# Attention pipeline rescheduled one slot deeper, with the decay weights moved to the scalar engine and input loading given a separate semaphore

A Trainium2 kernel in raw Bass, reviewed for correctness before it was run.

## The reference

~~~python
import numpy as np
import jax
import jax.numpy as jnp
def _softmax(x, axis=-1):
    return jax.nn.softmax(x, axis=axis)
def _gelu(x):
    return jax.nn.gelu(x, approximate=True)
def _silu(x):
    return jax.nn.silu(x)
def _sigmoid(x):
    return jax.nn.sigmoid(x)
def _layernorm(x, axis=-1, eps=1e-05):
    m = jnp.mean(x, axis=axis, keepdims=True)
    v = jnp.var(x, axis=axis, keepdims=True)
    return (x - m) / jnp.sqrt(v + eps)
def _scatter_add(tgt, idx, src, axis=0):
    return tgt.at[idx].add(src)
def _segment_sum(src, seg, n):
    return jax.ops.segment_sum(src, seg, n)
kernel_name = 'mk_prb_d1_jaxref_r8_cf0fcd'
def setup_inputs(seed: int=0):
    np.random.seed(seed)
    _w = jnp.asarray
    def _L0_attn_setup():
        import jax, jax.numpy as jnp
        import numpy as np
        N_HEAD = 16
        NEG_INF = jnp.finfo(jnp.float32).min
        key = jax.random.key(seed)
        k1, k2, k3, k4 = jax.random.split(key, 4)
        B, T, C = (4, 256, 128)
        x = jax.random.normal(k1, (B, T, C), dtype=jnp.float32)
        w_attn = jax.random.normal(k2, (C, 3 * C), dtype=jnp.float32) * C ** (-0.5)
        w_proj = jax.random.normal(k3, (C, C), dtype=jnp.float32) * C ** (-0.5)
        decay_raw = jax.random.normal(k4, (N_HEAD,), dtype=jnp.float32)
        return {'x': x, 'w_attn': w_attn, 'w_proj': w_proj, 'decay_raw': decay_raw}
    _L0_attn_in = _L0_attn_setup()
    def _L0_ffn_setup():
        import jax, jax.numpy as jnp
        import numpy as np
        B, T, D = (2, 256, 128)
        E, DFF, TOPK = (8, 512, 2)
        TEMPERATURE = 1.0
        key = jax.random.key(seed)
        k_x, k_w1, k_w2, k_r = jax.random.split(key, 4)
        x = jax.random.normal(k_x, (B, T, D), dtype=jnp.float32)
        W1 = jax.random.normal(k_w1, (E, DFF, D), dtype=jnp.float32) * 0.02
        W2 = jax.random.normal(k_w2, (E, D, DFF), dtype=jnp.float32) * 0.02
        Wr = jax.random.normal(k_r, (E, D), dtype=jnp.float32) * 0.02
        return {'x': x, 'W1': W1, 'W2': W2, 'Wr': Wr}
    _L0_ffn_in = _L0_ffn_setup()
    _d = {'L0_attn_x': _L0_attn_in['x'], 'L0_attn_w_attn': _L0_attn_in['w_attn'], 'L0_attn_w_proj': _L0_attn_in['w_proj'], 'L0_attn_decay_raw': _L0_attn_in['decay_raw'], 'L0_ffn_W1': _L0_ffn_in['W1'], 'L0_ffn_W2': _L0_ffn_in['W2'], 'L0_ffn_Wr': _L0_ffn_in['Wr']}
    _x0 = _d['L0_attn_x']
    _d['L0_attn_x'] = jax.random.normal(jax.random.fold_in(jax.random.key(seed), 1), (8, 512, 128), dtype=_x0.dtype)
    del _x0
    return _d
def reference(L0_attn_x, L0_attn_w_attn, L0_attn_w_proj, L0_attn_decay_raw, L0_ffn_W1, L0_ffn_W2, L0_ffn_Wr):
    def _L0_attn_ref(x, w_attn, w_proj, decay_raw):
        import jax, jax.numpy as jnp
        import numpy as np
        N_HEAD = 16
        NEG_INF = jnp.finfo(jnp.float32).min
        B, T, C = x.shape
        H = N_HEAD
        D = C // H
        qkv = x @ w_attn
        q, k, v = jnp.split(qkv, 3, axis=-1)
        q = q.reshape(B, T, H, D).transpose(0, 2, 1, 3)
        k = k.reshape(B, T, H, D).transpose(0, 2, 1, 3)
        v = v.reshape(B, T, H, D).transpose(0, 2, 1, 3)
        idx = jnp.arange(T)
        causal = jnp.where(idx[None, :] > idx[:, None], NEG_INF, 0.0).astype(jnp.float32)
        decay = jax.nn.softplus(decay_raw)
        dist = jnp.maximum(idx[:, None] - idx[None, :], 0).astype(jnp.float32)
        log1p_dist = jnp.log1p(dist)
        logw = -jnp.log1p(decay[:, None, None] * log1p_dist)
        attn_mask = causal[None, :, :] + logw
        scores = jnp.einsum('bhqd,bhkd->bhqk', q, k) * (1.0 / jnp.sqrt(jnp.float32(D)))
        scores = scores + attn_mask[None]
        att = jax.nn.softmax(scores, axis=-1)
        y = jnp.einsum('bhqk,bhkd->bhqd', att, v)
        y = y.transpose(0, 2, 1, 3).reshape(B, T, C)
        return y @ w_proj
    def _L0_ffn_ref(x, W1, W2, Wr):
        import jax, jax.numpy as jnp
        import numpy as np
        B, T, D = (2, 256, 128)
        E, DFF, TOPK = (8, 512, 2)
        TEMPERATURE = 1.0
        logits = jnp.einsum('btd,ed->bte', x, Wr)
        probs = jax.nn.softmax(logits / TEMPERATURE, axis=-1)
        topk_vals, topk_idx = jax.lax.top_k(probs, TOPK)
        router_weights = topk_vals / topk_vals.sum(-1, keepdims=True)
        one_hot = jax.nn.one_hot(topk_idx, E, dtype=x.dtype)
        gate = jnp.einsum('btk,btke->bte', router_weights, one_hot)
        h = jax.nn.silu(jnp.einsum('btd,efd->btef', x, W1))
        y = jnp.einsum('btef,edf->bted', h, W2)
        out = jnp.einsum('bte,bted->btd', gate, y)
        return out
    x = L0_attn_x
    xn = _layernorm(x, axis=-1)
    x = x + _L0_attn_ref(xn, L0_attn_w_attn, L0_attn_w_proj, L0_attn_decay_raw) + _L0_ffn_ref(xn, L0_ffn_W1, L0_ffn_W2, L0_ffn_Wr)
    return x
_drawn_inputs = setup_inputs
def setup_inputs(seed=0):
    import zlib
    import numpy as np
    out = dict(_drawn_inputs(seed))
    spreads = {}
    factors = {}
    for name, (base, spread) in spreads.items():
        noise = np.random.default_rng([zlib.crc32(name.encode()), seed]).standard_normal(out[name].shape)
        drawn = base * np.exp(spread * noise) if base else spread * noise
        out[name] = jnp.asarray(drawn.astype(out[name].dtype))
    for name, factor in factors.items():
        out[name] = (out[name] * factor).astype(out[name].dtype)
    return out
~~~

## The kernel before

This version passed the check below.

~~~python
from contextlib import ExitStack
import concourse.bass as bass
from concourse import mybir
F32 = mybir.dt.float32
F32R = mybir.dt.float32r
BF16 = mybir.dt.bfloat16
ALU = mybir.AluOpType
ACT = mybir.ActivationFunctionType
AX = mybir.AxisListType
P = 128
BATCH, SEQ, C = 8, 512, 128
HEADS = 16
HD = C // HEADS
QUADS = 4
QROWS = P // QUADS
GROUPS = HEADS // QUADS
NGROUP = BATCH * GROUPS
TILES = SEQ // P
NTILE = BATCH * TILES
EXPERTS, DFF = 8, 512
FT = DFF // P
EPS = 1e-5
SCALE = float(HD) ** -0.5
NEG = -3.0e38
ROW_HI, ROW_LO, ROW_HI2 = 8, 16, 24
P1_UNITS = 10
P2_UNITS = 5
DVE_UNITS = (4,)
POOL_UNITS = (0, 1, 2, 3)
P1_ALL, P2_ALL = P1_UNITS * NGROUP, P2_UNITS * NGROUP
H_UNITS = 2 * EXPERTS
GAP_STEP = 12
LOOP_FIRST, LOOP_SLOTS, LOOP_TIMES = 3, 8, 3
LAST_SLOT = NGROUP + 3
def slot_steps(n):
    steps = []
    def step(kind, index, limit, *more):
        if 0 <= index < limit:
            steps.append((kind, index - n, *more))
    def per_batch(kind, phase):
        if (n - phase) % GROUPS == 0:
            b = (n - phase) // GROUPS
            if 0 <= b < BATCH and not (kind in ("LN1", "LN2", "XT", "V", "LG") and b == 0):
                steps.append((kind, b * GROUPS - n))
    step("HL", n - 1, NGROUP)
    step("P1", n, NGROUP, 0, 2)
    step("MT", n - 1, NGROUP)
    per_batch("LN1", -3)
    step("Q", n + 1, NGROUP)
    step("P1", n, NGROUP, 2, 4)
    step("P2", n - 1, NGROUP, 0)
    step("K", n + 1, NGROUP)
    step("P1", n, NGROUP, 4, 6)
    step("P2", n - 1, NGROUP, 1)
    step("PV", n - 2, NGROUP, 0)
    step("NT", n - 3, NGROUP)
    per_batch("LN2", -2)
    step("P1", n, NGROUP, 6, 8)
    step("P2", n - 1, NGROUP, 2)
    step("PV", n - 2, NGROUP, 1)
    per_batch("XT", -2)
    per_batch("V", -1)
    per_batch("YT", 6)
    step("P1", n, NGROUP, 8, 10)
    step("P2", n - 1, NGROUP, 3)
    step("PV", n - 2, NGROUP, 2)
    per_batch("LG", -1)
    per_batch("PJ", 6)
    step("P2", n - 1, NGROUP, 4)
    step("PV", n - 2, NGROUP, 3)
    return steps
PROLOGUE = [("LN1", 0), ("LN2", 0), ("XT", 0), ("V", 0), ("LG", 0), ("Q", 0), ("K", 0)]
MISC_KINDS = ("XT", "V", "LG", "Q", "K", "MT", "NT", "YT", "PJ")
def misc_uses():
    uses = {}
    for kind, d in PROLOGUE:
        if kind in MISC_KINDS:
            uses[kind, d] = len(uses)
    for n in range(LAST_SLOT):
        for kind, d, *_ in slot_steps(n):
            if kind in MISC_KINDS:
                uses[kind, n + d] = len(uses)
    return uses
MISC = misc_uses()
MISC_PERIOD = MISC["MT", 8 + 8] - MISC["MT", 8]
class At:
    def __init__(self, i, c):
        if isinstance(i, int):
            self.i, self.c, self.looped = 0, LOOP_SLOTS * i + c, False
        else:
            self.i, self.c, self.looped = i, c, True
    def groups(self, per, more=0):
        k = per * self.c + more
        return self.i * (per * LOOP_SLOTS) + k if self.looped else k
    def batches(self, per, more=0):
        k = per * (self.c // GROUPS) + more
        return self.i * (per * LOOP_SLOTS // GROUPS) + k if self.looped else k
    def misc(self, kind, more=0):
        k = MISC[kind, self.c] + more
        return self.i * MISC_PERIOD + k if self.looped else k
    def first(self):
        return not self.looped and self.c == 0
    @property
    def g(self):
        return self.c % GROUPS
    def ring(self, size):
        return self.c % size
    @property
    def parity(self):
        return self.c // GROUPS % 2
def run_slots(eng, steps):
    def slot(i, c, n):
        for kind, d, *more in slot_steps(n):
            if kind in steps:
                steps[kind](At(i, c + d), *more)
    for kind, d in PROLOGUE:
        if kind in steps:
            steps[kind](At(0, d))
    for n in range(LOOP_FIRST):
        slot(0, n, n)
    with eng.Fori(0, LOOP_TIMES) as i:
        for c in range(LOOP_FIRST, LOOP_FIRST + LOOP_SLOTS):
            slot(i, c, c)
    done = LOOP_FIRST + LOOP_SLOTS * LOOP_TIMES
    for n in range(done, LAST_SLOT):
        slot(0, n, n)
def build(nc, x_in, w_attn, w_proj, decay_raw, w1t, w2t, wrt, out):
    with ExitStack() as ctx:
        def sb(name, shape, dt=F32):
            return ctx.enter_context(nc.sbuf_tensor(name, shape, dt))
        def sem(name):
            return ctx.enter_context(nc.semaphore(name))
        ps1 = ctx.enter_context(nc.psum_tensor("ps1", [P, 2, 512], F32))
        ps2 = ctx.enter_context(nc.psum_tensor("ps2", [P, 2, 2, 512], F32))
        psO = ctx.enter_context(nc.psum_tensor("psO", [P, 512], F32))
        psM = ctx.enter_context(nc.psum_tensor("psM", [P, 512], F32))
        ident = sb("ident", [P, P])
        ident_bf = sb("ident_bf", [P, P], BF16)
        mask_q = sb("mask_q", [P, P], BF16)
        mask_k = sb("mask_k", [P, P], BF16)
        lo_row_q = sb("lo_row_q", [P, 1])
        lo_row_k = sb("lo_row_k", [P, 1])
        one_row_k = sb("one_row_k", [P, 1])
        minus_half = sb("minus_half", [P, TILES])
        w_qkv = sb("w_qkv", [P, 3 * C])
        wq_rows = sb("wq_rows", [P, GROUPS, P])
        wk_rows = sb("wk_rows", [P, GROUPS, P])
        wo = sb("wo", [P, C])
        wr = sb("wr", [P, EXPERTS])
        decay = sb("decay", [P, HEADS])
        decay_in = sb("decay_in", [P, HEADS])
        dec_neg = sb("dec_neg", [P, HEADS])
        dec_abs = sb("dec_abs", [P, HEADS])
        dec_exp = sb("dec_exp", [P, HEADS])
        dec_log = sb("dec_log", [P, HEADS])
        wdist = sb("wdist", [P, HEADS, SEQ])
        w1 = wdist[:, HEADS // 2:, :].rearrange("p h s -> p (h s)")
        w2 = wdist[:, 0:HEADS // 2, :].rearrange("p h s -> p (h s)").rearrange("p (f c) -> p f c", c=C)
        x_all = sb("x_all", [P, NTILE, C])
        xt_all = sb("xt_all", [P, BATCH * SEQ])
        logits = sb("logits", [P, NTILE * EXPERTS])
        stats = sb("stats", [P, TILES, 6])
        mean = sb("mean", [P, 2, TILES])
        between = sb("between", [P, 2, TILES])
        var_eps = sb("var_eps", [P, 2, TILES])
        rstd = sb("rstd", [P, 2, TILES])
        xn = sb("xn", [P, 2, TILES, C])
        xt = sb("xt", [P, 2, SEQ])
        values = sb("values", [P, 2, TILES, HEADS, QROWS])
        y = sb("y", [P, 2, TILES, C])
        yt = sb("yt", [P, SEQ])
        q_rows = sb("q_rows", [P, 4, SEQ], F32R)
        k_rows = sb("k_rows", [P, 2, SEQ], F32R)
        k_heads = [sb(f"k_heads{r}", [P, QUADS, SEQ], F32R) for r in range(4)]
        hi_part = sb("hi_part", [P, SEQ])
        neg_max = sb("neg_max", [P, 2, TILES, QUADS])
        max_cols = sb("max_cols", [P, 2, TILES, QUADS, QROWS])
        probs = sb("probs", [P, 2, P2_UNITS, 1024])
        hidden = probs[:, :, 0:2, :]
        o_rows = sb("o_rows", [P, 2, SEQ])
        rden = sb("rden", [P, TILES, QUADS])
        dist = sb("dist", [P, SEQ])
        log_dist = sb("log_dist", [P, SEQ])
        masked = sb("masked", [P, NTILE, EXPERTS])
        pick1 = sb("pick1", [P, NTILE, EXPERTS])
        pick2 = sb("pick2", [P, NTILE, EXPERTS])
        gates = sb("gates", [P, NTILE, EXPERTS])
        rank = sb("rank", [P, EXPERTS])
        top1 = sb("top1", [P, NTILE])
        top2 = sb("top2", [P, NTILE])
        best = sb("best", [P, NTILE])
        gap_exp = sb("gap_exp", [P, NTILE])
        gate1 = sb("gate1", [P, NTILE])
        gate2 = sb("gate2", [P, NTILE])
        consts_dma = sem("consts_dma")
        x_loaded = sem("x_loaded")
        zeroed = sem("zeroed")
        pool_consts = sem("pool_consts")
        w_rows_ready = sem("w_rows_ready")
        wdist_ready = sem("wdist_ready")
        stats_ready = sem("stats_ready")
        var_ready = sem("var_ready")
        rstd_ready = sem("rstd_ready")
        xn_ready = sem("xn_ready")
        misc_full = sem("misc_full")
        misc_free = sem("misc_free")
        hi_ready = sem("hi_ready")
        k_loaded = sem("k_loaded")
        p1_full = sem("p1_full")
        p1_free = sem("p1_free")
        max_hi = sem("max_hi")
        max_ready = sem("max_ready")
        p2_full = sem("p2_full")
        exp_ready = sem("exp_ready")
        pool_probs = sem("pool_probs")
        dve_probs = sem("dve_probs")
        pv_full = sem("pv_full")
        o_ready = sem("o_ready")
        den_ready = sem("den_ready")
        xt_stored = sem("xt_stored")
        gates_step = sem("gates_step")
        gates_ready = sem("gates_ready")
        out_stored = sem("out_stored")
        experts_dma = sem("experts_dma")
        ident_ready = sem("ident_ready")
        row_masks = sem("row_masks")
        row_masks_step = sem("row_masks_step")
        gap_ready = sem("gap_ready")
        dve_init = sem("dve_init")
        act_init = sem("act_init")
        def unit_heads(w):
            return range(QUADS) if w == 4 else range(2 * (w % 2), 2 * (w % 2) + 2)
        def apply_decay(eng, at, w):
            heads = unit_heads(w)
            unit = probs[:, at.ring(2), w, :].rearrange("p (h k) -> p h k", h=len(heads))
            weights = wdist[:, at.g * QUADS + heads[0]:at.g * QUADS + heads[-1] + 1, :]
            parts = [(0, 384), (384, 512)] if w in (2, 3) else [(0, 1024 // len(heads))]
            for a, b in parts:
                last = eng.tensor_tensor(unit[:, :, a:b], unit[:, :, a:b], weights[:, :, 0:b - a], ALU.mult)
            return last
        N_POOL_CONSTS = 4
        with nc.Block() as block:
            @block.sync
            def _(sp):
                def x_rows(b):
                    return x_in[b].rearrange("(t p) c -> p t c", p=P)
                sp.dma_start(x_all[:, 0:TILES, :], x_rows(0)).then_inc(x_loaded, 16)
                sp.dma_start(w_qkv[:], w_attn).then_inc(consts_dma, 16)
                sp.dma_start(wr[:], wrt).then_inc(consts_dma, 16)
                sp.dma_start(decay_in[:], decay_raw.rearrange("(a h) -> a h", a=1).broadcast_to([P, HEADS])
                             ).then_inc(consts_dma, 16)
                sp.dma_start(wo[:], w_proj).then_inc(consts_dma, 16)
                sp.dma_start(x_all[:, TILES:, :], x_in[1:].rearrange("b (t p) c -> p (b t) c", p=P)
                             ).then_inc(x_loaded, 16)
                sp.wait_ge(zeroed, 4)
                def k_step(at):
                    sp.wait_ge(misc_free, at.misc("K", 1))
                    for quad in range(QUADS):
                        rows = slice(quad * QROWS, (quad + 1) * QROWS)
                        sp.dma_start(k_heads[at.ring(4)][rows, quad, :].bitcast(F32),
                                     k_rows[rows, at.ring(2), :].bitcast(F32)).then_inc(k_loaded, 16)
                def xt_step(at):
                    sp.wait_ge(misc_free, at.misc("XT", 1))
                    sp.dma_start(xt_all[:, bass.ds(at.batches(SEQ), SEQ)],
                                 xt[:, at.parity, :]).then_inc(xt_stored, 16)
                run_slots(sp, {"K": k_step, "XT": xt_step})
                sp.wait_ge(pool_probs, len(POOL_UNITS) * NGROUP)
                sp.wait_ge(dve_probs, NGROUP)
                sp.dma_start(w1, w1t).then_inc(experts_dma, 16)
                sp.dma_start(w2, w2t.rearrange("e (f p) c -> p (e f) c", p=P)).then_inc(experts_dma, 16)
                with sp.Fori(0, BATCH) as b:
                    sp.wait_ge(p1_free, P1_ALL + EXPERTS * b + EXPERTS)
                    sp.dma_start(out[bass.ds(b, 1)].rearrange("b (t p) c -> p (b t) c", p=P),
                                 x_all[:, bass.ds(b * TILES, TILES), :]).then_inc(out_stored, 16)
                sp.wait_ge(out_stored, 16 * BATCH)
                sp.wait_ge(xt_stored, 16 * BATCH)
            @block.gpsimd
            def _(pool):
                nc.gpsimd.memset(ident[:], 1.0).then_inc(pool_consts, 1)
                nc.gpsimd.memset(mask_q[:], 0.0).then_inc(pool_consts, 1)
                nc.gpsimd.memset(mask_k[:], 0.0).then_inc(pool_consts, 1)
                nc.gpsimd.memset(minus_half[:], -0.5).then_inc(pool_consts, 1)
                pool.wait_ge(pool_consts, 4)
                nc.gpsimd.affine_select(out=ident[:], in_=ident[:], compare_op=ALU.is_equal, fill=0.0, base=0,
                                        pattern=[[-1, P]], channel_multiplier=1).then_inc(ident_ready, 1)
                nc.gpsimd.affine_select(out=mask_q[:], in_=mask_q[:], compare_op=ALU.is_ge, fill=NEG, base=0,
                                        pattern=[[-1, P]], channel_multiplier=1).then_inc(ident_ready, 1)
                nc.gpsimd.affine_select(out=mask_k[:], in_=mask_k[:], compare_op=ALU.is_ge, fill=NEG, base=0,
                                        pattern=[[1, P]], channel_multiplier=-1).then_inc(ident_ready, 1)
                nc.gpsimd.iota(dist[:], pattern=[[1, SEQ]], base=0, channel_multiplier=-1,
                               allow_small_or_imprecise_dtypes=True).then_inc(ident_ready, 1)
                nc.gpsimd.iota(rank[:], pattern=[[-1, EXPERTS]], base=EXPERTS, channel_multiplier=0,
                               allow_small_or_imprecise_dtypes=True).then_inc(ident_ready, 1)
                pool.wait_ge(ident_ready, 1)
                nc.gpsimd.tensor_copy(ident_bf[:], ident[:]).then_inc(ident_ready, 1)
                for t in k_heads:
                    nc.gpsimd.memset(t[:].bitcast(F32), 0.0).then_inc(zeroed, 1)
                def ln1_step(at):
                    pool.wait_ge(var_ready, at.batches(3, 3))
                    nc.gpsimd.tensor_tensor(rstd[:, at.parity, :], var_eps[:, at.parity, :], minus_half[:],
                                            ALU.pow).then_inc(rstd_ready, 1)
                def p2_step(at, w):
                    if w not in POOL_UNITS:
                        return
                    if at.first() and w == 0:
                        pool.wait_ge(wdist_ready, 1)
                    pool.wait_ge(exp_ready, at.groups(P2_UNITS, w + 1))
                    apply_decay(nc.gpsimd, at, w).then_inc(pool_probs, 1)
                run_slots(pool, {"LN1": ln1_step, "P2": p2_step})
            @block.scalar
            def _(act):
                act.wait_ge(dve_init, 2)
                nc.scalar.activation(dec_exp[:], dec_abs[:], ACT.Exp, scale=-1.0).then_inc(act_init, 1)
                act.wait_ge(act_init, 1)
                nc.scalar.activation(dec_log[:], dec_exp[:], ACT.Ln, bias=1.0).then_inc(act_init, 1)
                act.wait_ge(dve_init, 3)
                nc.scalar.activation(log_dist[:], dist[:], ACT.Ln, bias=1.0).then_inc(act_init, 1)
                act.wait_ge(row_masks, 2)
                def hi_step(kind, rows, number):
                    def step(at):
                        act.wait_ge(misc_full, at.misc(kind, 1))
                        nc.scalar.activation(hi_part[:].bitcast(F32R), psM[:], ACT.Copy,
                                             scale=rows[:, 0:1]).then_inc(hi_ready, 1)
                    return step
                def xt_step(at):
                    act.wait_ge(misc_full, at.misc("XT", 1))
                    if not at.looped and at.c < 8:
                        pass
                    else:
                        act.wait_ge(xt_stored, at.batches(16, -16))
                    nc.scalar.activation(xt[:, at.parity, :], psM[:], ACT.Copy).then_inc(misc_free, 1)
                def v_step(at):
                    act.wait_ge(misc_full, at.misc("V", 1))
                    nc.scalar.activation(values[:, at.parity, :, :, 0:HD],
                                         psM[:].rearrange("p (t h d) -> p t h d", t=TILES, h=HEADS),
                                         ACT.Copy).then_inc(misc_free, 1)
                def lg_step(at):
                    act.wait_ge(misc_full, at.misc("LG", 1))
                    n = TILES * EXPERTS
                    nc.scalar.activation(logits[:, bass.ds(at.batches(n), n)], psM[:, 0:n],
                                         ACT.Copy).then_inc(misc_free, 1)
                def p2_step(at, w):
                    act.wait_ge(p2_full, at.groups(P2_UNITS, w + 1))
                    nc.scalar.activation(probs[:, at.ring(2), w, :],
                                         ps2[:, (at.c * P2_UNITS + w) % 2].rearrange("p a b -> p (a b)"),
                                         ACT.Exp).then_inc(exp_ready, 1)
                def pv_step(at, chunk):
                    if chunk == 3:
                        act.wait_ge(pv_full, at.groups(1, 1))
                        nc.scalar.activation(o_rows[:, at.ring(2), :], psO[:], ACT.Copy).then_inc(o_ready, 1)
                def yt_step(at):
                    act.wait_ge(misc_full, at.misc("YT", 1))
                    nc.scalar.activation(yt[:], psM[:], ACT.Copy).then_inc(misc_free, 1)
                run_slots(act, {"Q": hi_step("Q", lo_row_q, 1), "K": hi_step("K", lo_row_k, 2), "XT": xt_step,
                                "V": v_step, "LG": lg_step, "P2": p2_step, "PV": pv_step, "YT": yt_step})
                act.wait_ge(gates_step, GAP_STEP)
                nc.scalar.activation(gap_exp[:], gap_exp[:], ACT.Exp).then_inc(gap_ready, 1)
                with act.Fori(0, BATCH) as b:
                    for u in range(H_UNITS):
                        act.wait_ge(p2_full, P2_ALL + H_UNITS * b + u + 1)
                        e = u // 2
                        nc.scalar.activation(hidden[:, e % 2, u % 2, :],
                                             ps2[:, u % 2].rearrange("p a b -> p (a b)"),
                                             ACT.Silu).then_inc(exp_ready, 1)
            @block.vector
            def _(dve):
                nc.vector.memset(values[:], 0.0).then_inc(dve_init, 1)
                dve.wait_ge(consts_dma, 16 * 4)
                nc.vector.tensor_scalar(dec_neg[:], decay_in[:], -1.0, None, ALU.mult).then_inc(row_masks_step, 1)
                dve.wait_ge(row_masks_step, 1)
                nc.vector.tensor_tensor(dec_abs[:], decay_in[:], dec_neg[:], ALU.max).then_inc(dve_init, 1)
                dve.wait_ge(ident_ready, 6)
                nc.vector.tensor_scalar(dist[:], dist[:], 0.0, None, ALU.max).then_inc(dve_init, 1)
                cols = ident[:].rearrange("p (q r) -> p q r", q=QUADS)
                for t, a, b in ((lo_row_q, ROW_LO, ROW_HI2), (lo_row_k, ROW_HI2, QROWS), (one_row_k, 0, 2)):
                    nc.vector.tensor_reduce(t[:], cols[:, :, a:b], AX.XY, ALU.add).then_inc(row_masks, 1)
                nc.vector.memset(wq_rows[:], 0.0).then_inc(row_masks_step, 1)
                nc.vector.memset(wk_rows[:], 0.0).then_inc(row_masks_step, 1)
                nc.vector.memset(max_cols[:], 0.0).then_inc(row_masks_step, 1)
                dve.wait_ge(dve_init, 1)
                nc.vector.memset(values[:, :, :, :, HD:HD + 1], 1.0).then_inc(row_masks_step, 1)
                dve.wait_ge(row_masks_step, 5)
                for first in (ROW_HI, ROW_LO, ROW_HI2):
                    for t, w, scale in ((wq_rows, 0, SCALE), (wk_rows, C, 1.0)):
                        nc.vector.tensor_scalar(
                            t[:].rearrange("p g (q r) -> p (g q) r", q=QUADS)[:, :, first:first + HD],
                            w_qkv[:, w:w + C].rearrange("p (h d) -> p h d", h=HEADS),
                            scale, None, ALU.mult).then_inc(w_rows_ready, 1)
                def decay_weights():
                    dve.wait_ge(act_init, 2)
                    nc.vector.scalar_tensor_tensor(out=decay[:], in0=decay_in[:], scalar=0.0, in1=dec_log[:],
                                                   op0=ALU.max, op1=ALU.add).then_inc(row_masks_step, 1)
                    dve.wait_ge(row_masks_step, 6)
                    dve.wait_ge(act_init, 3)
                    for h in range(HEADS):
                        nc.vector.tensor_scalar(wdist[:, h, :], log_dist[:], decay[:, h:h + 1], 1.0,
                                                ALU.mult, ALU.add).then_inc(row_masks_step, 1)
                    dve.wait_ge(row_masks_step, 6 + HEADS)
                    nc.vector.reciprocal(wdist[:], wdist[:]).then_inc(wdist_ready, 1)
                def ln1_step(at):
                    dve.wait_ge(x_loaded, 16 if at.first() else 32)
                    for t in range(TILES):
                        last = nc.vector.bn_stats(stats[:, t, :], x_all[:, bass.ds(at.batches(TILES, t), 1), :]
                                                  .rearrange("p a c -> p (a c)"))
                    last.then_inc(stats_ready, 1)
                    dve.wait_ge(stats_ready, at.batches(1, 1))
                    r = at.parity
                    even, odd = stats[:, :, 0:3], stats[:, :, 3:6]
                    v = nc.vector
                    v.tensor_tensor(mean[:, r, :], even[:, :, 1], odd[:, :, 1], ALU.add)
                    v.tensor_tensor(between[:, r, :], even[:, :, 1], odd[:, :, 1], ALU.subtract)
                    v.tensor_tensor(var_eps[:, r, :], even[:, :, 2], odd[:, :, 2], ALU.add).then_inc(var_ready, 1)
                    dve.wait_ge(var_ready, at.batches(3, 1))
                    v.tensor_scalar(mean[:, r, :], mean[:, r, :], 0.5, None, ALU.mult)
                    v.tensor_tensor(between[:, r, :], between[:, r, :], between[:, r, :], ALU.mult)
                    v.tensor_scalar(var_eps[:, r, :], var_eps[:, r, :], 1.0 / C, EPS, ALU.mult,
                                    ALU.add).then_inc(var_ready, 1)
                    dve.wait_ge(var_ready, at.batches(3, 2))
                    v.scalar_tensor_tensor(out=var_eps[:, r, :], in0=between[:, r, :], scalar=0.25,
                                           in1=var_eps[:, r, :], op0=ALU.mult,
                                           op1=ALU.add).then_inc(var_ready, 1)
                def ln2_step(at):
                    dve.wait_ge(rstd_ready, at.batches(1, 1))
                    for t in range(TILES):
                        last = nc.vector.tensor_scalar(
                            xn[:, at.parity, t, :],
                            x_all[:, bass.ds(at.batches(TILES, t), 1), :].rearrange("p a c -> p (a c)"),
                            mean[:, at.parity, t:t + 1], rstd[:, at.parity, t:t + 1], ALU.subtract, ALU.mult)
                    last.then_inc(xn_ready, 1)
                def q_step(at):
                    dve.wait_ge(hi_ready, at.groups(2, 1))
                    nc.vector.tensor_tensor(q_rows[:, at.ring(4), :], psM[:], hi_part[:],
                                            ALU.subtract).then_inc(misc_free, 1)
                def k_step(at):
                    dve.wait_ge(hi_ready, at.groups(2, 2))
                    nc.vector.scalar_tensor_tensor(out=k_rows[:, at.ring(2), :], in0=psM[:],
                                                   scalar=one_row_k[:, 0:1], in1=hi_part[:], op0=ALU.add,
                                                   op1=ALU.subtract).then_inc(misc_free, 1)
                def p1_step(at, u0, u1):
                    for u in range(u0, u1):
                        bank = ps1[:, u % 2]
                        r = at.ring(2)
                        dve.wait_ge(p1_full, at.groups(P1_UNITS, u + 1))
                        pair, v = u // 5, u % 5
                        if v < 2:
                            todo = [(bank[:, 0:512], neg_max[:, r, 3, 2 * pair + v:2 * pair + v + 1])]
                        elif v < 4:
                            q = 2 * pair + v - 2
                            todo = [(bank[:, 0:384], neg_max[:, r, 2, q:q + 1]),
                                    (bank[:, 384:512], neg_max[:, r, 0, q:q + 1])]
                        else:
                            todo = [(bank.rearrange("p (h k) -> p h k", h=2),
                                     neg_max[:, r, 1, 2 * pair:2 * pair + 2])]
                        for src, dst in todo:
                            last = nc.vector.tensor_reduce(dst, src, AX.X, ALU.max, negate=True)
                        last.then_inc(p1_free, 1)
                def hl_step(at):
                    dve.wait_ge(p1_free, at.groups(P1_UNITS, P1_UNITS))
                    r = at.ring(2)
                    hi = max_cols[:, r, :, :, 0]
                    nc.vector.tensor_copy(hi.bitcast(F32R), neg_max[:, r]).then_inc(max_hi, 1)
                    dve.wait_ge(max_hi, at.groups(1, 1))
                    nc.vector.tensor_tensor(max_cols[:, r, :, :, 1], neg_max[:, r], hi,
                                            ALU.subtract).then_inc(max_ready, 1)
                def mt_step(at):
                    dve.wait_ge(misc_full, at.misc("MT", 1))
                    q = q_rows[:, at.ring(4), :]
                    nc.vector.tensor_tensor(q, psM[:], q.bitcast(F32), ALU.add).then_inc(misc_free, 1)
                def p2_step(at, w):
                    if w == 4:
                        dve.wait_ge(exp_ready, at.groups(P2_UNITS, 5))
                        apply_decay(nc.vector, at, 4).then_inc(dve_probs, 1)
                def nt_step(at):
                    dve.wait_ge(misc_full, at.misc("NT", 1))
                    o = psM[:].rearrange("p (t q r) -> p t q r", t=TILES, q=QUADS)
                    nc.vector.reciprocal(rden[:], o[:, :, :, HD]).then_inc(den_ready, 1)
                    dve.wait_ge(den_ready, at.groups(1, 1))
                    c0 = at.g * QUADS * HD
                    nc.vector.tensor_tensor(
                        y[:, at.parity, :, c0:c0 + QUADS * HD].rearrange("p t (q d) -> p t q d", q=QUADS),
                        o[:, :, :, 0:HD],
                        rden[:].rearrange("p t (q a) -> p t q a", a=1).broadcast_to([P, TILES, QUADS, HD]),
                        ALU.mult).then_inc(misc_free, 1)
                def pj_step(at):
                    dve.wait_ge(misc_full, at.misc("PJ", 1))
                    x = x_all[:, bass.ds(at.batches(TILES), TILES), :]
                    nc.vector.tensor_tensor(x, psM[:].rearrange("p (t c) -> p t c", t=TILES), x,
                                            ALU.add).then_inc(misc_free, 1)
                def q_step_and_weights(at):
                    q_step(at)
                    if at.first():
                        decay_weights()
                run_slots(dve, {"LN1": ln1_step, "LN2": ln2_step, "Q": q_step_and_weights, "K": k_step,
                                "P1": p1_step, "HL": hl_step, "MT": mt_step, "P2": p2_step, "NT": nt_step,
                                "PJ": pj_step})
                done = [0]
                def step(instruction):
                    done[0] += 1
                    instruction.then_inc(gates_step, 1)
                    dve.wait_ge(gates_step, done[0])
                v = nc.vector
                lg = logits[:].rearrange("p (t e) -> p t e", e=EXPERTS)
                def wide(t):
                    return t[:].rearrange("p (t a) -> p t a", a=1).broadcast_to([P, NTILE, EXPERTS])
                ranks = rank[:].rearrange("p (a e) -> p a e", a=1).broadcast_to([P, NTILE, EXPERTS])
                dve.wait_ge(misc_free, len(MISC))
                def first_of_best(src, top, pick):
                    step(v.tensor_reduce(top[:], src, AX.X, ALU.max))
                    step(v.tensor_tensor(pick[:], src, wide(top), ALU.is_equal))
                    step(v.tensor_tensor(pick[:], pick[:], ranks, ALU.mult))
                    step(v.tensor_reduce(best[:], pick[:], AX.X, ALU.max))
                    step(v.tensor_tensor(pick[:], pick[:], wide(best), ALU.is_equal))
                first_of_best(lg, top1, pick1)
                step(v.scalar_tensor_tensor(out=masked[:], in0=pick1[:], scalar=NEG, in1=lg,
                                            op0=ALU.mult, op1=ALU.add))
                first_of_best(masked[:], top2, pick2)
                step(v.tensor_tensor(gap_exp[:], top2[:], top1[:], ALU.subtract))
                assert done[0] == GAP_STEP
                dve.wait_ge(gap_ready, 1)
                step(v.tensor_scalar(gate1[:], gap_exp[:], 1.0, None, ALU.add))
                step(v.reciprocal(gate1[:], gate1[:]))
                step(v.tensor_tensor(gate2[:], gate1[:], gap_exp[:], ALU.mult))
                step(v.tensor_tensor(pick1[:], pick1[:], wide(gate1), ALU.mult))
                step(v.tensor_tensor(pick2[:], pick2[:], wide(gate2), ALU.mult))
                step(v.tensor_tensor(gates[:], pick1[:], pick2[:], ALU.add))
                with dve.Fori(0, BATCH) as b:
                    for e in range(EXPERTS):
                        dve.wait_ge(p1_full, P1_ALL + EXPERTS * b + e + 1)
                        dve.wait_ge(p1_free, P1_ALL + EXPERTS * b + e)
                        for t in range(TILES):
                            x = x_all[:, bass.ds(b * TILES + t, 1), :].rearrange("p a c -> p (a c)")
                            gate = gates[:, bass.ds(b * TILES + t, 1), e]
                            last = v.scalar_tensor_tensor(out=x, in0=ps1[:, e % 2, t * C:(t + 1) * C],
                                                          scalar=gate, in1=x, op0=ALU.mult, op1=ALU.add)
                        last.then_inc(p1_free, 1)
            @block.tensor
            def _(pe):
                pe.wait_ge(ident_ready, 6)
                pe.wait_ge(w_rows_ready, 6)
                mm = nc.tensor.matmul
                def misc_use(at, kind):
                    if MISC[kind, at.c] or at.looped:
                        pe.wait_ge(misc_free, at.misc(kind))
                def transposes(src):
                    for t in range(TILES):
                        last = nc.tensor.transpose(psM[:, t * P:(t + 1) * P], src(t), ident[:])
                    last.then_inc(misc_full, 1)
                def xt_step(at):
                    misc_use(at, "XT")
                    pe.wait_ge(xn_ready, at.batches(1, 1))
                    transposes(lambda t: xn[:, at.parity, t, :])
                def v_step(at):
                    misc_use(at, "V")
                    for t in range(TILES):
                        last = mm(psM[:, t * C:(t + 1) * C], xt[:, at.parity, t * P:(t + 1) * P],
                                  w_qkv[:, 2 * C:3 * C], start=True, stop=True)
                    last.then_inc(misc_full, 1)
                def lg_step(at):
                    misc_use(at, "LG")
                    for t in range(TILES):
                        last = mm(psM[:, t * EXPERTS:(t + 1) * EXPERTS], xt[:, at.parity, t * P:(t + 1) * P],
                                  wr[:], start=True, stop=True)
                    last.then_inc(misc_full, 1)
                def rows_step(kind, w):
                    def step(at):
                        misc_use(at, kind)
                        mm(psM[:], w[:, at.g, :], xt[:, at.parity, :], start=True, stop=True).then_inc(misc_full, 1)
                    return step
                def p1_step(at, u0, u1):
                    q = q_rows[:, at.ring(4), :]
                    k = k_heads[at.ring(4)]
                    def scores(dst, tile, quad):
                        n = (tile + 1) * P
                        mm(dst[:, 0:n], q[:, tile * P:n], k[:, quad, 0:n], start=True, stop=False)
                        return mm(dst[:, n - P:n], ident_bf[:], mask_q[:], start=False, stop=True)
                    if u0 == 0:
                        pe.wait_ge(misc_free, at.misc("K", 1))
                        pe.wait_ge(k_loaded, at.groups(64, 64))
                    for u in range(u0, u1):
                        if at.looped or at.c * P1_UNITS + u >= 2:
                            pe.wait_ge(p1_free, at.groups(P1_UNITS, u - 1))
                        bank = ps1[:, u % 2]
                        pair, v = u // 5, u % 5
                        if v < 2:
                            last = scores(bank, 3, 2 * pair + v)
                        elif v < 4:
                            scores(bank[:, 0:384], 2, 2 * pair + v - 2)
                            last = scores(bank[:, 384:512], 0, 2 * pair + v - 2)
                        else:
                            scores(bank[:, 0:256], 1, 2 * pair)
                            last = scores(bank[:, 256:512], 1, 2 * pair + 1)
                        last.then_inc(p1_full, 1)
                def mt_step(at):
                    misc_use(at, "MT")
                    pe.wait_ge(max_ready, at.groups(1, 1))
                    transposes(lambda t: max_cols[:, at.ring(2), t].rearrange("p q r -> p (q r)"))
                def p2_step(at, w):
                    q = q_rows[:, at.ring(4), :]
                    k = k_heads[at.ring(4)]
                    if w == 0:
                        pe.wait_ge(misc_free, at.misc("MT", 1))
                    if at.looped or at.c * P2_UNITS + w >= 2:
                        pe.wait_ge(exp_ready, at.groups(P2_UNITS, w - 1))
                    pair = ps2[:, (at.c * P2_UNITS + w) % 2]
                    def scores(dst, tile, quad):
                        a = tile * P
                        mm(dst, k[:, quad, a:a + P], q[:, a:], start=True, stop=False)
                        return mm(dst[:, 0:P], ident_bf[:], mask_k[:], start=False, stop=True)
                    for s, quad in enumerate(unit_heads(w)):
                        if w < 2:
                            last = scores(pair[:, s, :], 0, quad)
                        elif w < 4:
                            scores(pair[:, s, 0:384], 1, quad)
                            last = scores(pair[:, s, 384:512], 3, quad)
                        else:
                            last = scores(pair[:, s // 2, s % 2 * 256:s % 2 * 256 + 256], 2, quad)
                    last.then_inc(p2_full, 1)
                def pv_step(at, chunk):
                    if chunk == 0 and (at.looped or at.c > 0):
                        pe.wait_ge(o_ready, at.groups(1))
                    if chunk == 3:
                        pe.wait_ge(dve_probs, at.groups(1, 1))
                    else:
                        pe.wait_ge(pool_probs, at.groups(4, 2 if chunk == 0 else 4))
                    tile = (0, 1, 3, 2)[chunk]
                    for quad in range(QUADS):
                        unit, a, n = {0: (quad // 2, quad % 2 * 512, 512), 1: (2 + quad // 2, quad % 2 * 512, 384),
                                      3: (2 + quad // 2, quad % 2 * 512 + 384, 128), 2: (4, quad * 256, 256)}[tile]
                        last = mm(psO[quad * QROWS:(quad + 1) * QROWS, tile * P:],
                                  values[:, at.parity, tile, at.g * QUADS + quad, :],
                                  probs[:, at.ring(2), unit, a:a + n], start=(chunk == 0), stop=(chunk == 3))
                    if chunk == 3:
                        last.then_inc(pv_full, 1)
                def nt_step(at):
                    misc_use(at, "NT")
                    pe.wait_ge(o_ready, at.groups(1, 1))
                    transposes(lambda t: o_rows[:, at.ring(2), t * P:(t + 1) * P])
                def yt_step(at):
                    misc_use(at, "YT")
                    transposes(lambda t: y[:, at.parity, t, :])
                def pj_step(at):
                    misc_use(at, "PJ")
                    for t in range(TILES):
                        last = mm(psM[:, t * C:(t + 1) * C], yt[:, t * P:(t + 1) * P], wo[:], start=True, stop=True)
                    last.then_inc(misc_full, 1)
                run_slots(pe, {"XT": xt_step, "V": v_step, "LG": lg_step, "Q": rows_step("Q", wq_rows),
                               "K": rows_step("K", wk_rows), "P1": p1_step, "MT": mt_step, "P2": p2_step,
                               "PV": pv_step, "NT": nt_step, "YT": yt_step, "PJ": pj_step})
                pe.wait_ge(experts_dma, 32)
                pe.wait_ge(xt_stored, 16 * BATCH)
                with pe.Fori(0, BATCH) as b:
                    tokens = xt_all[:, bass.ds(b * SEQ, SEQ)]
                    def up(e):
                        for u in range(2):
                            k = 2 * e + u
                            pe.wait_ge(exp_ready, P2_ALL + H_UNITS * b + k - 1)
                            for s in range(2):
                                f = e * FT + 2 * u + s
                                last = mm(ps2[:, u, s, :], w1[:, f * P:(f + 1) * P], tokens, start=True, stop=True)
                            last.then_inc(p2_full, 1)
                    def down(e):
                        pe.wait_ge(exp_ready, P2_ALL + H_UNITS * b + 2 * e + 2)
                        pe.wait_ge(p1_free, P1_ALL + EXPERTS * b + e - 1)
                        for t in range(TILES):
                            for f in range(FT):
                                h = hidden[:, e % 2, f // 2, f % 2 * 512 + t * P:f % 2 * 512 + (t + 1) * P]
                                last = mm(ps1[:, e % 2, t * C:(t + 1) * C], h, w2[:, e * FT + f, :],
                                          start=(f == 0), stop=(f == FT - 1))
                        last.then_inc(p1_full, 1)
                    up(0)
                    for e in range(EXPERTS):
                        if e + 1 < EXPERTS:
                            up(e + 1)
                        down(e)
def kernel(L0_attn_x, L0_attn_w_attn, L0_attn_w_proj, L0_attn_decay_raw, L0_ffn_W1, L0_ffn_W2, L0_ffn_Wr):
    import numpy as np
    import concourse.bacc as bacc
    from concourse.bass_utils import run_bass_kernel_spmd
    nc = bacc.Bacc("TRN2", target_bir_lowering=False, num_devices=1)
    arrays = {
        "x": np.asarray(L0_attn_x),
        "w_attn": np.asarray(L0_attn_w_attn),
        "w_proj": np.asarray(L0_attn_w_proj),
        "decay_raw": np.asarray(L0_attn_decay_raw),
        "w1t": np.asarray(L0_ffn_W1).transpose(2, 0, 1).reshape(C, EXPERTS * DFF),
        "w2t": np.asarray(L0_ffn_W2).transpose(0, 2, 1),
        "wrt": np.asarray(L0_ffn_Wr).T,
    }
    arrays = {k: np.ascontiguousarray(v) for k, v in arrays.items()}
    args = [nc.dram_tensor(k, v.shape, mybir.dt.from_np(v.dtype), kind="ExternalInput").ap() for k, v in arrays.items()]
    out = nc.dram_tensor("out", (BATCH, SEQ, C), F32, kind="ExternalOutput").ap()
    build(nc, *args, out)
    return run_bass_kernel_spmd(nc, [arrays], core_ids=[0]).results[0]["out"]
~~~

## The change

The change gives the software pipeline more slack. The second score pass now runs two slots behind the first, with PV three behind and normalisation four behind, and the steps inside a slot are reordered to match. The decay table is built on the scalar engine as exp(-ln(1 + decay * log_dist)), one head group at a time, so the vector engine loses a long reciprocal and consumers wait only for their own group. LayerNorm distinguishes the first batch's load from the load of the rest through two semaphores.

~~~diff
--- before.py
+++ after.py
@@ -29,10 +29,10 @@
 POOL_UNITS = (0, 1, 2, 3)
 P1_ALL, P2_ALL = P1_UNITS * NGROUP, P2_UNITS * NGROUP
 H_UNITS = 2 * EXPERTS
 GAP_STEP = 12
-LOOP_FIRST, LOOP_SLOTS, LOOP_TIMES = 3, 8, 3
-LAST_SLOT = NGROUP + 3
+LOOP_FIRST, LOOP_SLOTS, LOOP_TIMES = 5, 8, 3
+LAST_SLOT = NGROUP + 5
 def slot_steps(n):
     steps = []
     def step(kind, index, limit, *more):
         if 0 <= index < limit:
@@ -43,32 +43,32 @@
             if 0 <= b < BATCH and not (kind in ("LN1", "LN2", "XT", "V", "LG") and b == 0):
                 steps.append((kind, b * GROUPS - n))
     step("HL", n - 1, NGROUP)
     step("P1", n, NGROUP, 0, 2)
+    step("P2", n - 2, NGROUP, 0)
+    step("Q", n + 1, NGROUP)
+    step("PV", n - 3, NGROUP, 0)
+    step("P1", n, NGROUP, 2, 4)
+    per_batch("LN1", -3)
+    per_batch("LN2", -2)
+    step("P2", n - 2, NGROUP, 1)
+    step("K", n + 1, NGROUP)
+    step("PV", n - 3, NGROUP, 1)
+    step("P1", n, NGROUP, 4, 6)
+    step("P2", n - 2, NGROUP, 2)
     step("MT", n - 1, NGROUP)
-    per_batch("LN1", -3)
-    step("Q", n + 1, NGROUP)
-    step("P1", n, NGROUP, 2, 4)
-    step("P2", n - 1, NGROUP, 0)
-    step("K", n + 1, NGROUP)
-    step("P1", n, NGROUP, 4, 6)
-    step("P2", n - 1, NGROUP, 1)
-    step("PV", n - 2, NGROUP, 0)
-    step("NT", n - 3, NGROUP)
-    per_batch("LN2", -2)
-    step("P1", n, NGROUP, 6, 8)
-    step("P2", n - 1, NGROUP, 2)
-    step("PV", n - 2, NGROUP, 1)
+    step("PV", n - 3, NGROUP, 2)
     per_batch("XT", -2)
     per_batch("V", -1)
-    per_batch("YT", 6)
+    step("P1", n, NGROUP, 6, 8)
+    step("P2", n - 2, NGROUP, 3)
+    step("NT", n - 4, NGROUP)
+    step("PV", n - 3, NGROUP, 3)
     step("P1", n, NGROUP, 8, 10)
-    step("P2", n - 1, NGROUP, 3)
-    step("PV", n - 2, NGROUP, 2)
     per_batch("LG", -1)
-    per_batch("PJ", 6)
-    step("P2", n - 1, NGROUP, 4)
-    step("PV", n - 2, NGROUP, 3)
+    step("P2", n - 2, NGROUP, 4)
+    per_batch("YT", 7)
+    per_batch("PJ", 8)
     return steps
 PROLOGUE = [("LN1", 0), ("LN2", 0), ("XT", 0), ("V", 0), ("LG", 0), ("Q", 0), ("K", 0)]
 MISC_KINDS = ("XT", "V", "LG", "Q", "K", "MT", "NT", "YT", "PJ")
 def misc_uses():
@@ -193,11 +193,14 @@
         gate1 = sb("gate1", [P, NTILE])
         gate2 = sb("gate2", [P, NTILE])
         consts_dma = sem("consts_dma")
         x_loaded = sem("x_loaded")
+        x_rest_loaded = sem("x_rest_loaded")
         zeroed = sem("zeroed")
         pool_consts = sem("pool_consts")
         w_rows_ready = sem("w_rows_ready")
+        decay_ready = sem("decay_ready")
+        wdist_log = sem("wdist_log")
         wdist_ready = sem("wdist_ready")
         stats_ready = sem("stats_ready")
         var_ready = sem("var_ready")
         rstd_ready = sem("rstd_ready")
@@ -301,10 +304,10 @@
                                             ALU.pow).then_inc(rstd_ready, 1)
                 def p2_step(at, w):
                     if w not in POOL_UNITS:
                         return
-                    if at.first() and w == 0:
-                        pool.wait_ge(wdist_ready, 1)
+                    if not at.looped and at.c < GROUPS:
+                        pool.wait_ge(wdist_ready, at.c + 1)
                     pool.wait_ge(exp_ready, at.groups(P2_UNITS, w + 1))
                     apply_decay(nc.gpsimd, at, w).then_inc(pool_probs, 1)
                 run_slots(pool, {"LN1": ln1_step, "P2": p2_step})
             @block.scalar
@@ -314,15 +317,30 @@
                 act.wait_ge(act_init, 1)
                 nc.scalar.activation(dec_log[:], dec_exp[:], ACT.Ln, bias=1.0).then_inc(act_init, 1)
                 act.wait_ge(dve_init, 3)
                 nc.scalar.activation(log_dist[:], dist[:], ACT.Ln, bias=1.0).then_inc(act_init, 1)
+                act.wait_ge(act_init, 3)
                 act.wait_ge(row_masks, 2)
                 def hi_step(kind, rows, number):
                     def step(at):
                         act.wait_ge(misc_full, at.misc(kind, 1))
                         nc.scalar.activation(hi_part[:].bitcast(F32R), psM[:], ACT.Copy,
                                              scale=rows[:, 0:1]).then_inc(hi_ready, 1)
                     return step
+                def decay_weights(g):
+                    act.wait_ge(decay_ready, 1)
+                    for h in range(g * QUADS, (g + 1) * QUADS):
+                        last = nc.scalar.activation(wdist[:, h, :], log_dist[:], ACT.Ln, bias=1.0,
+                                                    scale=decay[:, h:h + 1])
+                    last.then_inc(wdist_log, 1)
+                    act.wait_ge(wdist_log, g + 1)
+                    w = wdist[:, g * QUADS:(g + 1) * QUADS, :]
+                    nc.scalar.activation(w, w, ACT.Exp, scale=-1.0).then_inc(wdist_ready, 1)
+                def k_step(at):
+                    hi_step("K", lo_row_k, 2)(at)
+                    if not at.looped and at.c in (1, 2):
+                        decay_weights(2 * at.c - 2)
+                        decay_weights(2 * at.c - 1)
                 def xt_step(at):
                     act.wait_ge(misc_full, at.misc("XT", 1))
                     if not at.looped and at.c < 8:
                         pass
@@ -350,9 +368,9 @@
                         nc.scalar.activation(o_rows[:, at.ring(2), :], psO[:], ACT.Copy).then_inc(o_ready, 1)
                 def yt_step(at):
                     act.wait_ge(misc_full, at.misc("YT", 1))
                     nc.scalar.activation(yt[:], psM[:], ACT.Copy).then_inc(misc_free, 1)
-                run_slots(act, {"Q": hi_step("Q", lo_row_q, 1), "K": hi_step("K", lo_row_k, 2), "XT": xt_step,
+                run_slots(act, {"Q": hi_step("Q", lo_row_q, 1), "K": k_step, "XT": xt_step,
                                 "V": v_step, "LG": lg_step, "P2": p2_step, "PV": pv_step, "YT": yt_step})
                 act.wait_ge(gates_step, GAP_STEP)
                 nc.scalar.activation(gap_exp[:], gap_exp[:], ACT.Exp).then_inc(gap_ready, 1)
                 with act.Fori(0, BATCH) as b:
@@ -385,21 +403,13 @@
                         nc.vector.tensor_scalar(
                             t[:].rearrange("p g (q r) -> p (g q) r", q=QUADS)[:, :, first:first + HD],
                             w_qkv[:, w:w + C].rearrange("p (h d) -> p h d", h=HEADS),
                             scale, None, ALU.mult).then_inc(w_rows_ready, 1)
-                def decay_weights():
-                    dve.wait_ge(act_init, 2)
-                    nc.vector.scalar_tensor_tensor(out=decay[:], in0=decay_in[:], scalar=0.0, in1=dec_log[:],
-                                                   op0=ALU.max, op1=ALU.add).then_inc(row_masks_step, 1)
-                    dve.wait_ge(row_masks_step, 6)
-                    dve.wait_ge(act_init, 3)
-                    for h in range(HEADS):
-                        nc.vector.tensor_scalar(wdist[:, h, :], log_dist[:], decay[:, h:h + 1], 1.0,
-                                                ALU.mult, ALU.add).then_inc(row_masks_step, 1)
-                    dve.wait_ge(row_masks_step, 6 + HEADS)
-                    nc.vector.reciprocal(wdist[:], wdist[:]).then_inc(wdist_ready, 1)
+                dve.wait_ge(act_init, 2)
+                nc.vector.scalar_tensor_tensor(out=decay[:], in0=decay_in[:], scalar=0.0, in1=dec_log[:],
+                                               op0=ALU.max, op1=ALU.add).then_inc(decay_ready, 1)
                 def ln1_step(at):
-                    dve.wait_ge(x_loaded, 16 if at.first() else 32)
+                    dve.wait_ge(x_loaded if at.first() else x_rest_loaded, 16)
                     for t in range(TILES):
                         last = nc.vector.bn_stats(stats[:, t, :], x_all[:, bass.ds(at.batches(TILES, t), 1), :]
                                                   .rearrange("p a c -> p (a c)"))
                     last.then_inc(stats_ready, 1)
@@ -466,9 +476,11 @@
                     dve.wait_ge(misc_full, at.misc("MT", 1))
                     q = q_rows[:, at.ring(4), :]
                     nc.vector.tensor_tensor(q, psM[:], q.bitcast(F32), ALU.add).then_inc(misc_free, 1)
                 def p2_step(at, w):
-                    if w == 4:
+                    if w in DVE_UNITS:
+                        if not at.looped and at.c < GROUPS:
+                            dve.wait_ge(wdist_ready, at.c + 1)
                         dve.wait_ge(exp_ready, at.groups(P2_UNITS, 5))
                         apply_decay(nc.vector, at, 4).then_inc(dve_probs, 1)
                 def nt_step(at):
                     dve.wait_ge(misc_full, at.misc("NT", 1))
@@ -485,13 +497,9 @@
                     dve.wait_ge(misc_full, at.misc("PJ", 1))
                     x = x_all[:, bass.ds(at.batches(TILES), TILES), :]
                     nc.vector.tensor_tensor(x, psM[:].rearrange("p (t c) -> p t c", t=TILES), x,
                                             ALU.add).then_inc(misc_free, 1)
-                def q_step_and_weights(at):
-                    q_step(at)
-                    if at.first():
-                        decay_weights()
-                run_slots(dve, {"LN1": ln1_step, "LN2": ln2_step, "Q": q_step_and_weights, "K": k_step,
+                run_slots(dve, {"LN1": ln1_step, "LN2": ln2_step, "Q": q_step, "K": k_step,
                                 "P1": p1_step, "HL": hl_step, "MT": mt_step, "P2": p2_step, "NT": nt_step,
                                 "PJ": pj_step})
                 done = [0]
                 def step(instruction):
~~~

## The check

The check is the build for the chip, then a run in the instruction-level simulator with its race detector on. The run must end, and the outputs must be finite and agree with the reference within bounds. The ways it can end:

A. it passes
B. a data race: two accesses to the same memory (SBUF, PSUM or DRAM) that nothing orders, a PSUM bank conflict among them
C. a semaphore race: a wait that different increments can meet, or an increment or clear that is not ordered with a wait and can change what the wait sees
D. deadlock or hang: instructions wait on each other for ever, whether the build finds the cycle, the simulator stops, or the run times out
E. NaN or inf turns up in an output or on the way
F. wrong values: finite, but they differ from the reference by more than the check allows
G. a read of memory that was never written or still holds another tile's data, or an access out of bounds
H. the build refuses the kernel: no space, an operand or instruction that the hardware rules do not allow, or a check of the builder such as low-precision accumulation
I. the chip stops the program with an error

## The review, before the run

**Input loading (least trusted).** `x_rest_loaded = sem("x_rest_loaded")` is new. LN1 now waits with `dve.wait_ge(x_loaded if at.first() else x_rest_loaded, 16)`.

The sync block has no hunk: the line offset is +3 both after the semaphore hunk and at the next one, in the gpsimd block. Its second load, `sp.dma_start(x_all[:, TILES:, :], ...)`, therefore still ends in `.then_inc(x_loaded, 16)`. No instruction in the kernel increments `x_rest_loaded`. `x_loaded` reaches 32 and `x_rest_loaded` stays at 0.

**When the wait is met.**
- The prologue's LN1 has `at.first()` true, waits `x_loaded >= 16`, and passes.
- `per_batch("LN1", -3)` fires when (n+3) % 4 == 0, so batch 1 falls in slot 1. There c = 4, `first()` is false, and DVE waits for 16 on a semaphore that is 0.
- By then DVE has done HL(0), P1(1) units 0–3 and Q(2). It never reaches K(2).

**How the stall spreads.**
- Misc uses run XT0=0, V0=1, LG0=2, Q0=3, K0=4, Q1=5, K1=6, Q2=7, K2=8, MT0=9.
- PE finishes K2's matmul and P1(1) units 4 and 5, which need `p1_free` 13 and 14; DVE has given 14.
- PE then waits at MT0 for `misc_free >= 9`. The count is 8, because DVE frees K2 only after LN1.
- SP waits for the same 9 before loading `k_heads` for group 2.
- GpSimd waits for `var_ready` 6 and sees 3.
- ACT writes K2's `hi_part`, finishes decay groups 2 and 3, then waits for Q3's `misc_full`.
- Nothing can move. The Trainium skill's page on debugging hangs names an unsatisfiable semaphore wait as a usual cause.

**Could something fail earlier?**
- `x_loaded` keeps its two DMAs and the wait at 16. The passing version had the same arrangement.
- `decay`: DVE waits `act_init` 2 for `dec_log`, writes, and increments `decay_ready`. ACT waits for 1. `log_dist` is covered by `act.wait_ge(act_init, 3)`. There is no cycle, since ACT's Exp and Ln need only `dve_init`.
- `wdist`: four Ln instructions, then `wdist_log` g+1, then the in-place Exp, then `wdist_ready` g+1. Pool and DVE wait `at.c + 1` for the first four groups.
- Numerics: 1 + decay * log_dist is at least 1, so Ln and Exp are finite and the product equals the old reciprocal. Only activation-table error is added.
- `row_masks_step` loses its later increments together with their waits. The remaining wait for 5 still matches five increments.
- `hi_part` for K2 is written after PE saw Q2's `misc_free`, so DVE has finished reading the old value.
- Builder rules: pointer scale, immediate bias and 3-D operands are ordinary activation forms. SBUF use is unchanged.

**The deeper schedule itself.**
- The loop covers slots 5–28 and the tail 29–36. PJ(7) lands at slot 36, inside `LAST_SLOT` = 37. All kinds are periodic over the loop.
- `k_heads` and `q_rows` (ring 4): group n+1 reuses group n-3, whose P2 ran on PE in slot n-1.
- `probs` (ring 2): P2(g) in slot g+2 follows PV(g-2) in slot g+1 on PE, and ACT waits on `p2_full`.
- `values`: V(b) in slot 4b-1 follows the last PV of batch b-2 in slot 4b-2.
- `max_cols` and `o_rows` (ring 2): each slot is rewritten only after PE's transpose of the earlier group.
- `y`: the batch's last NT comes before YT in slot 4b+7, and PJ follows in the next slot.

The reordering holds up. The failure is the missing producer: the second x load would have to increment `x_rest_loaded`.

Chances: A 1%, B 2%, C 2%, D 93%, E 0.5%, F 0.5%, G 0.5%, H 0.5%, I 0%.

Forecast: D

## The result

The version deadlocked.

~~~text
DeadlockException: Deadlock detected!
simulate(): machine quiescent with 30 timeline(s) still parked — deadlock:
  core 0 I-1177: parked on SemWait { wait: SyncWait { sync_type: semaphore, id: 102, ant_name: Some("x_rest_loaded"), wait_mode: sem_ge_imm, wait_value: Some(16), wait_reg: None }, receive_overhead_ns: 7 }
  core 0 I-1178: parked on DeviceAcquire { device: Engine { engine: DVE, component: WAIT_STAGE }, role: OTHER, parts: DeviceParts { mask: 65535, mode: 0 } }
  core 0 I-1179: parked on DeviceAcquire { device: Engine { engine: DVE, component: WAIT_STAGE }, role: OTHER, parts: DeviceParts { mask: 65535, mode: 0 } }
  core 0 I-1180: parked on DeviceAcquire { device: Engine { engine: DVE, component: WAIT_STAGE }, role: OTHER, parts: DeviceParts { mask: 65535, mode: 0 } }
  core 0 I-1182: parked on DeviceAcquire { device: Engine { engine: DVE, component: WAIT_STAGE }, role: OTHER, parts: DeviceParts { mask: 65535, mode: 0 } }
  core 0 I-1183: parked on DeviceAcquire { device: Engine { engine: DVE, component: WAIT_STAGE }, role: OTHER, parts: DeviceParts { mask: 65535, mode: 0 } }
  core 0 I-1184: parked on DeviceAcquire { device: Engine { engine: DVE, component: WAIT_STAGE }, role: OTHER, parts: DeviceParts { mask: 65535, mode: 0 } }
  core 0 I-1186: parked on DeviceAcquire { device: Engine { engine: DVE, component: WAIT_STAGE }, role: OTHER, parts: DeviceParts { mask: 65535, mode: 0 } }
  core 0 I-1187: parked on DeviceAcquire { device: Engine { engine: DVE, component: WAIT_STAGE }, role: OTHER, parts: DeviceParts { mask: 65535, mode: 0 } }
  core 0 I-1194: parked on DeviceAcquire { device: Engine { engine: DVE, component: ISSUE_QUEUE }, role: OTHER, parts: DeviceParts { mask: 65535, mode: 0 } }
  core 0 I-246: parked on SemWait { wait: SyncWait { sync_type: semaphore, id: 110, ant_name: Some("var_ready"), wait_mode: sem_ge_imm, wait_value: Some(6), wait_reg: None }, receive_overhead_ns: 35 }
  core 0 I-248: parked on DeviceAcquire { device: Engine { engine: Pool, component: WAIT_STAGE }, role: OTHER, parts: DeviceParts { mask: 65535, mode: 0 } }
  core 0 I-2643: parked on SemWait { wait: SyncWait { sync_type: semaphore, id: 114, ant_name: Some("misc_free"), wait_mode: sem_ge_imm, wait_value: Some(9), wait_reg: None }, receive_overhead_ns: 12 }
  core 0 I-559: parked on SemWait { wait: SyncWait { sync_type: semaphore, id: 121, ant_name: Some("p2_full"), wait_mode: sem_ge_imm, wait_value: Some(1), wait_reg: None }, receive_overhead_ns: 8 }
  core 0 I-561: parked on DeviceAcquir
~~~

## The repair

A later version passed the same check. Against the failing version:

~~~diff
--- before.py
+++ after.py
@@ -254,7 +254,7 @@
                              ).then_inc(consts_dma, 16)
                 sp.dma_start(wo[:], w_proj).then_inc(consts_dma, 16)
                 sp.dma_start(x_all[:, TILES:, :], x_in[1:].rearrange("b (t p) c -> p (b t) c", p=P)
-                             ).then_inc(x_loaded, 16)
+                             ).then_inc(x_rest_loaded, 16)
                 sp.wait_ge(zeroed, 4)
                 def k_step(at):
                     sp.wait_ge(misc_free, at.misc("K", 1))
~~~

## Why

**Cause.** The change adds `x_rest_loaded = sem("x_rest_loaded")` and makes LayerNorm wait with `dve.wait_ge(x_loaded if at.first() else x_rest_loaded, 16)`. The change does not touch the sync block, so the load of `x_all[:, TILES:, :]` still ends in `.then_inc(x_loaded, 16)`. Nothing increments `x_rest_loaded`. It stays at 0, while `x_loaded` can reach 32 and no wait needs more than 16 of it.

**Where DVE stops.** The prologue's LN1 has `at.first()` true and waits on `x_loaded`, so it passes. `per_batch("LN1", -3)` fires when (n + 3) is a multiple of 4, first at slot 1, before the loop. There `c` is 4 and the wait is on `x_rest_loaded`. In slot 1 DVE's order is HL(0), P1(1) units 0 and 1, Q(2), P1(1) units 2 and 3, LN1 of batch 1, K(2). DVE stops at LN1. The tool shows this as I-1177 parked on `x_rest_loaded` with value 16, with DVE instructions queued behind it.

**How the others stop.**
- `misc_free` has 8 increments: XT0, V0, LG0, Q0, K0, Q1, K1 and Q2. The ninth belongs to DVE's K(2), which follows the stuck LN1.
- PE's MT(0) is use number 9 and comes after P1(1) units 4 and 5, which need `p1_free` 13 and 14 and have 14. It waits for `misc_free` 9. SP's K(2) load waits for the same value. I-2643 shows that value but does not name its engine.
- GpSimd's second LN1 waits for `at.batches(3, 3)`, which is 6 for `c` = 4. DVE has given 3. This is I-246.
- ACT finishes K(2) and decay groups 2 and 3. Its next step in slot 2 is P2(0) unit 0, because `step("P2", n - 2, NGROUP, 0)` now precedes Q. It waits for `p2_full` 1, which is I-559. PE issues that unit in slot 2, behind the MT(0) of slot 1.

Each of these waits therefore leads back to DVE. There is no cycle at the root: DVE waits for an event that no instruction produces.

**Repair.** The only line that differs replaces `.then_inc(x_loaded, 16)` with `.then_inc(x_rest_loaded, 16)` on the second load. That gives the wait its producer, tied to the transfer that writes batches 1 to 7. This is a cure: the consumers of those rows wait for the DMA that writes them. It also leaves `x_loaded` to a single transfer.

The deeper schedule, the reordered steps, the decay table on ACT and its new semaphores are identical in the passing version, so they did not cause this failure and passed the check once it was gone.

**Not settled.** The tool's list is cut, so not all 30 parked timelines can be matched to code. The result is one run per version, and nothing shows a chip run.

## On a chip

It would do harm on a chip: the wait for 16 has no producer anywhere in the kernel, so DVE would stall and the other engines would stop behind it. The absence of a producer rests on the code, and the Trainium skill's page "Debugging Trainium Hangs" lists an unsatisfiable set of semaphore waits among the usual kernel-level causes of a hang. No chip run is shown.

## The review in hindsight

The review was right. The deciding step was to look for an increment of the new semaphore and to note that the diff has no hunk in the sync block. The unchanged +3 line offset agrees with that but would not show it alone, since replacing one line, as the repair does, leaves the offset the same. Counting LN1 of batch 1 into slot 1 and `misc_free` to 8 then gave the stall, and the tool's values 16, 9 and 6 agree.

There is one real flaw. The review says that ACT "finishes decay groups 2 and 3, then waits for Q3's `misc_full`". The tool shows a wait on `p2_full` for 1. In slot 2 the changed order puts `step("P2", n - 2, NGROUP, 0)` before the Q step, and ACT runs both, so P2(0) unit 0 comes first. Reading `slot_steps(2)` in order for ACT would have shown it. The forecast does not depend on it.

The review also passed over `x_loaded` with "The passing version had the same arrangement". That arrangement has two loads raise one semaphore, which the repair also removes.

## What to carry to other kernels

When a change splits one semaphore into two, list every `then_inc` and every `wait_ge` of both names, and check that each wait's value can be reached from increments that exist. A wait that is reached, asks for more than 0 and names a semaphore that starts at 0 and that nothing raises does not end, whatever the rest of the schedule does. The first use may still pass because it waits on the old name, so trace the first trip that takes the new branch. When reading a deadlock report, look for a parked wait whose producer is absent; here the other waits that could be matched led back to it.
